# A change to a kernel

A Trainium2 kernel in raw Bass. Each change is traced through the code before it is run; then its result is given, and at the end why.

## The inputs

From the reference program:

~~~python
kernel_name = 'mk_vit_tower_cls_d1_tok_img1024_r4_aed929'
~~~

The reference program's inputs, by name, type and shape:

~~~text
x: float32 [32, 3, 96, 96]
cls_tok: float32 [1, 1, 256]
L0_tok_w: float32 [256, 768]
L0_tok_b: float32 [256]
L0_tok_cls_token: float32 [256]
L0_tok_pos: float32 [37, 256]
L0_attn_mask: int32 [2, 512]
L0_attn_Wq: float32 [256, 256]
L0_attn_Wk: float32 [256, 256]
L0_attn_Wv: float32 [256, 256]
L0_attn_gq: float32 [16]
L0_attn_bq: float32 [16]
L0_attn_gk: float32 [16]
L0_attn_bk: float32 [16]
L0_attn_Wo: float32 [256, 256]
L0_attn_bo: float32 [256]
L0_ffn_ln_gamma: float32 [256]
L0_ffn_ln_beta: float32 [256]
L0_ffn_abel_w: float32 [256, 256]
L0_ffn_abel_b: float32 [256]
L0_ffn_moe_gate_w: float32 [256, 8]
L0_ffn_moe_gate_b: float32 [8]
L0_ffn_ew1: float32 [8, 256, 512]
L0_ffn_eb1: float32 [8, 512]
L0_ffn_ew2: float32 [8, 512, 256]
L0_ffn_eb2: float32 [8, 256]
L0_ffn_gens: float32 [3, 256, 256]
L0_ffn_gc_w: float32 [512, 1]
L0_ffn_gc_b: float32 [1]
~~~

## The kernel

This version passes the check below. Parts that the changes do not touch are left out, as marked.

~~~python
from contextlib import ExitStack
import concourse.bass as bass
import numpy as np
from concourse import mybir
B, SEQ, D = 32, 38, 256
IPT = 3
T = IPT * SEQ
NT = -(-B // IPT)
TLAST = B * SEQ - (NT - 1) * T
FK = 6
NH, HD = 16, 16
VW = HD + 1
E, HID = 8, 512
NS = (2 * B * SEQ + E * 127) // 128
PW = D + E
EPS = 1e-5
NEG = -1e30
G = 3
# ... lines 19 to 31 stand in the diff
    fp32, bf16, i32, u32 = mybir.dt.float32, mybir.dt.bfloat16, mybir.dt.int32, mybir.dt.uint32
    ALU, ACT, AX = mybir.AluOpType, mybir.ActivationFunctionType, mybir.AxisListType
    ds = bass.ds
    ctx = ExitStack()
    with ctx:
        def sb(name, width, dt=fp32):
# ... lines 38 to 45 stand in the diff
        wo_sb = sb("wo_sb", 2 * D)
        w1_sb = sb("w1_sb", 2 * 2 * HID)
# ... lines 48 to 57 left out
        row_sb = sb("row_sb", NROW)
        con_sb = sb("con_sb", NCONST)
        idb_sb = sb("idb_sb", T, bf16)
        maskb_sb = sb("maskb_sb", T, bf16)
        h_sb = sb("h_sb", NT * D)
        hb_sb = sb("hb_sb", NT * D)
        h1_sb = sb("h1_sb", NT * D)
        qk_sb = sb("qk_sb", NT * 2 * D)
        v_sb = sb("v_sb", NT * NH * VW)
        stage_sb = sb("stage_sb", 2 * D)
        xT_sb = sb("xT_sb", 2 * 2 * T)
        sq_sb = sb("sq_sb", 2 * 2 * D)
        qn_sb = sb("qn_sb", 2 * 2 * D)
        p_sb = sb("p_sb", 2 * NH * T)
        pT_sb = sb("pT_sb", 2 * 4 * T)
        att_sb = sb("att_sb", 2 * D)
# ... lines 74 to 78 left out
        r1_sb = sb("r1_sb", NT)
        rr_sb = sb("rr_sb", 6 * NT)
# ... lines 81 to 86 stand in the diff
        wt_sb = sb("wt_sb", 4 * NT)
        z_sb = sb("z_sb", 4 * NT)
        nrm_sb = sb("nrm_sb", 16)
        nrmi_sb = sb("nrmi_sb", 4, i32)
# ... lines 91 to 93 left out
        y_sb = p_sb[:, E * D:E * D + G * 512]
# ... lines 95 to 110 left out
        A4 = [qk_sb[:, (6 + n) * 512:(7 + n) * 512] for n in range(G)]
        poly = [qk_sb[:, 9 * 512:10 * 512], qk_sb[:, 10 * 512:11 * 512], spare_sb[:, 0:512]]
        A4T = [spare_sb[:, 512:1024], sq_sb[:, 0:512], sq_sb[:, 512:1024]]
        A = [a_sb[:, n * 512:(n + 1) * 512] for n in range(G)]
        AT = [aT_sb[:, n * 512:(n + 1) * 512] for n in range(G)]
# ... lines 116 to 122 stand in the diff
        rt8_sb = pT_sb[:, 320:320 + 8 * E]
        ef_sb = pT_sb[:, 384:384 + NS]
        top_sb = att_sb[:, 0:NT * 8]
        stat_sb = idx_sb[:, 0:NT * 6].bitcast(fp32)
        xs_sb, xsT_sb = qn_sb[:, 0:2 * D], qn_sb[:, 2 * D:4 * D]
        ys_sb = pT_sb
        bank = [ctx.enter_context(nc.psum_tensor(f"bank{n}", [128, 512], fp32)) for n in range(8)]
        d_tok = [sem(f"d_tok{k}") for k in range(FK)]
# ... lines 131 to 139 stand in the diff
        dve_chain, pool_chain = sem("dve_chain"), sem("pool_chain")
        embedded, h_added_cr = sem("embedded"), sem("h_added_cr")
        stats1, rstd1, hb_set = sem("stats1"), sem("rstd1"), sem("hb_set")
        w_centred, xh_set, xh_turned, xT_set_cr = sem("w_centred"), sem("xh_set"), sem("xh_turned"), sem("xT_set_cr")
        qk_made, v_made, qk_squared_cr, v_kept_cr, ss_set_cr = (
            sem("qk_made"), sem("v_made"), sem("qk_squared_cr"), sem("v_kept_cr"), sem("ss_set_cr"))
        rstd_qk = sem("rstd_qk")
        qn_set, turned, evac_cr = sem("qn_set"), sem("turned"), sem("evac_cr")
        gains_set, scaled_set, affine_set, high_set, low_set, idr_set = (
            sem("gains_set"), sem("scaled_set"), sem("affine_set"), sem("high_set"), sem("low_set"), sem("idr_set"))
        scored, shifted_cr, max_set, probs_set = sem("scored"), sem("shifted_cr"), sem("max_set"), sem("probs_set")
        pv_made, rc_set, att_set_c1, wo_made, h1_added_c1 = (
            sem("pv_made"), sem("rc_set"), sem("att_set"), sem("wo_made"), sem("h1_added"))
        h1_stats, rstd2 = sem("h1_stats"), sem("rstd2")
        zs_set, z_turned, zT_set_cr, pre_made, pre_kept_cr = (
            sem("zs_set"), sem("z_turned"), sem("zT_set_cr"), sem("pre_made"), sem("pre_kept_cr"))
# ... lines 156 to 161 stand in the diff
        var_set, root_set = sem("var_set"), sem("root_set")
        z_bounded = sem("z_bounded")
        poly_set, stats_done = sem("poly_set"), sem("stats_done")
        s_made, s_kept_cr, s_turned, s_evac = sem("s_made"), sem("s_kept_cr"), sem("s_turned"), sem("s_evac")
        e_made, e_kept, e_turned, e_evac = sem("e_made"), sem("e_kept"), sem("e_turned"), sem("e_evac")
# ... lines 167 to 175 stand in the diff
            return col_sb[:, c:c + 1]
        def pairs(eng, step, n):
            with eng.Fori(0, n // 2) as i:
                step(2 * i, 0)
                step(2 * i + 1, 1)
# ... lines 181 to 192 left out
        def real(t):
            return T if t < NT - 1 else TLAST
        def last_tile(t):
            return isinstance(t, int) and t == NT - 1
        def attn_tiles(eng, step):
            step(0, 0)
            with eng.Fori(0, 3) as i:
                step(2 * i + 1, 1)
                step(2 * i + 2, 0)
# ... lines 202 to 212 stand in the diff
            for t in range(1, 4):
                sp.dma_start(patch_sb[:, t * FK * T:(t + 1) * FK * T], patches[t]).then_inc(d_patch[t], 16)
            sp.dma_start(con_sb[:, :], consts).then_inc(d_con, 16)
            sp.dma_start(wqkv_sb[:, :], w_qkv).then_inc(d_qkv, 16)
            for t in range(4, NT):
                sp.wait_ge(embedded, t - 3)
# ... lines 219 to 229 stand in the diff
            sp.dma_start(aT_sb[:, :], gens_t).then_inc(d_gen, 16)
            sp.wait_ge(scored, 2 * NT)
            sp.dma_start(wpre_sb[:, :], w_pre).then_inc(d_pre, 16)
# ... lines 233 to 268 stand in the diff
            with sp.Fori(0, NT - 1) as t:
                out_tile(t)
            sp.wait_ge(out_set, NT)
            sp.dma_start(out[(NT - 1) * T:B * SEQ, :], h1_sb[0:TLAST, (NT - 1) * D:NT * D]).then_inc(d_out, 16)
            sp.wait_ge(d_out, 16 * NT)
        @block.gpsimd
        def _(pool):
            count = [0]
            def link(ins):
                count[0] += 1
                ins.then_inc(pool_chain, 1)
                pool.wait_ge(pool_chain, count[0])
            pool.memset(zero_sb, 0.0).then_inc(zero_set, 1)
            pool.memset(half_sb[:, :], -0.5).then_inc(half_set, 1)
            pool.memset(v_sb[:, :], 1.0).then_inc(half_set, 1)
            pool.wait_ge(half_set, 2)
            pool.wait_ge(zero_set, 1)
            for s in range(2):
                k0 = (24 * s + 8) * T
                pool.tensor_copy(qkT_sb[:, k0:k0 + 16 * T], zero_sb[:, 0:1].broadcast_to([128, 16 * T])).then_inc(k_cleared, 1)
# ... lines 289 to 338 left out
            pool.partition_all_reduce(nrm_sb[:, 7:8], nrm_sb[:, 6:7], 128, bass.bass_isa.ReduceOp.max).then_inc(n_max, 1)
            pool_step(8, 0)
            def rstd_pair(a, b, count):
# ... lines 342 to 352 left out
                link(pool.tensor_scalar(R[2], R[2], -1.0, None, ALU.mult))
                link(pool.tensor_tensor(R[3], m2, R[0], ALU.mult))
                link(pool.tensor_scalar(R[3], R[3], -1.0, None, ALU.mult))
# ... lines 356 to 382 stand in the diff
            act.dma_start(col_sb[:, :], cols).then_inc(d_con, 16)
            act.sem_inc(xT_set_cr, 2)
            act.sem_inc(qk_squared_cr, 2)
            act.sem_inc(evac_cr, 2)
            act.sem_inc(zT_set_cr, 2)
            act.sem_inc(gelu_cr, 2)
            def keep_xT(t, s):
                act.wait_ge(xh_turned, t + 1)
                nc.scalar.activation(xT_sb[:, s * 2 * T:(s + 1) * 2 * T], bank[s][:, 0:2 * T], ACT.Copy).then_inc(xT_set_cr, 1)
            def qkv_step(t, s, more=True):
# ... lines 393 to 397 left out
                nc.scalar.activation(sq_sb[0:T, s * 2 * D:(s + 1) * 2 * D], bank[4 + s][0:T, :], ACT.Square).then_inc(qk_squared_cr, 1)
# ... lines 399 to 466 left out
            def stage_z(t, s):
                nc.scalar.activation(stage_sb[0:T, s * D:(s + 1) * D], h1_sb[0:T, ds(t * D, D)], ACT.Identity,
                                     scale=rr_sb[0:T, ds(NT + t, 1)], bias=rr_sb[0:T, ds(2 * NT + t, 1)]).then_inc(zs_set, 1)
# ... lines 470 to 489 left out
            nc.scalar.activation(wt_sb[0:T, NT:2 * NT], wt_sb[0:T, 0:NT], ACT.Exp).then_inc(ratio_set, 1)
            act.wait_ge(pre_kept_cr, NT + 2)
            nc.scalar.activation(h1_sb[0:T, :].rearrange("p (t d) -> p t d", d=D),
                                 v_sb[0:T, 0:NT * PW].rearrange("p (t d) -> p t d", d=PW)[:, :, 0:D], ACT.Gelu).then_inc(abel_set, 1)
            x = 0
            for dst, b0 in ((A2, 5), (A3, 2), (A4, 5)):
                for n in range(G):
# ... lines 497 to 511 stand in the diff
                    last = nc.scalar.activation(xsT_sb[:, (2 * s + c) * 128:(2 * s + c + 1) * 128], bank[1][:, c * 128:(c + 1) * 128],
                                                ACT.Identity, scale=col(C_GAM + c), bias=col(C_BET + c))
# ... lines 514 to 516 left out
            def gelu(j, s, e):
                for c in range(4):
                    if c % 2 == 0:
                        act.wait_ge(hid_made, 2 * j + c // 2 + 1)
# ... lines 521 to 523 left out
                last.then_inc(gelu_cr, 1)
            def slot_step(j, s):
                keep_xsT(j + 2, s)
                gelu(j + 1, 1 - s, expert_of(j + 1))
            act.wait_ge(experts_set, 1)
# ... lines 529 to 546 stand in the diff
                nc.scalar.activation(xT_sb[:, s * 2 * T:(s + 1) * 2 * T], bank[s][:, 0:2 * T], ACT.Copy).then_inc(moeT_set, 1)
            def gate_exp(t):
                n = real(t)
# ... lines 550 to 564 stand in the diff
            def link(ins):
                count[0] += 1
                ins.then_inc(dve_chain, 1)
                dve.wait_ge(dve_chain, count[0])
            for s_ in (h_added_cr, v_kept_cr, ss_set_cr, shifted_cr, pre_kept_cr, ys_set_cr):
                dve.sem_inc(s_, 2)
            dve.sem_inc(s_kept_cr, G)
            dve.sem_inc(att_set_c1, 1)
            dve.sem_inc(h1_added_c1, 1)
# ... lines 574 to 577 left out
            nc.vector.tensor_copy(maskb_sb[0:T, :], con_sb[0:T, K_MASK:K_MASK + T]).then_inc(consts_set, 1)
            link(nc.vector.tensor_tensor(row_sb[0:T, R_BASE:R_BASE + D], row_sb[0:T, R_BASE:R_BASE + D], row_sb[0:T, R_POS:R_POS + D], ALU.add))
            def stats(src, t):
                nc.vector.bn_stats(stat_sb[0:T, ds(6 * t, 6)], src[0:T, ds(t * D, D)]).then_inc(stats_done, 1)
# ... lines 582 to 643 left out
            def norm_qk(t, s):
# ... lines 645 to 648 left out
                nc.vector.tensor_tensor(qn_sb[0:T, s * 2 * D:(s + 1) * 2 * D].rearrange("p (g d) -> p g d", d=HD),
                                        qk_sb[0:T, ds(t * 2 * D, 2 * D)].rearrange("p (g d) -> p g d", d=HD), r, ALU.mult).then_inc(qn_set, 1)
            def low(t, s):
                dve.wait_ge(high_set, t + 1)
                nc.vector.tensor_tensor(parts(s, 0, 1), normed(s, 0), parts(s, 0, 0), ALU.subtract).then_inc(low_set, 1)
            pairs(dve, qkv_step, EARLY)
            variance(0)
            for t in range(EARLY, NT):
# ... lines 657 to 660 left out
                    norm_qk(1, 1)
                elif t in (6, 8):
# ... lines 663 to 669 stand in the diff
                    dve.wait_ge(scored, 2 * t + hf + 1)
                    for b in range(2):
# ... lines 672 to 718 left out
            def scale_generators():
# ... lines 720 to 730 left out
                for m in (a_sb, aT_sb[:, :]):
                    nc.vector.tensor_scalar(m, m, nrm_sb[:, 12:13], None, ALU.mult).then_inc(n_scaled, 1)
# ... lines 733 to 738 left out
            stats(h1_sb, NT - 1)
            aggregate(mv2_sb, 8, NT, NT, h1_stats)
            dve.wait_ge(rstd2, 1)
# ... lines 742 to 748 stand in the diff
                nc.vector.tensor_tensor(v_sb[0:T, ds(t * PW, PW)], bank[2 + s][0:T, 0:PW], row_sb[0:T, R_PRE:R_PRE + PW],
                                        ALU.add).then_inc(pre_kept_cr, 1)
            pairs(dve, pre_step, NT - 1)
            pre_step(NT - 1, 0)
            dve.wait_ge(pre_kept_cr, NT + 2)
            for t in range(NT):
                nc.vector.max(top_sb[0:T, t * 8:(t + 1) * 8], v_sb[0:T, t * PW + D:(t + 1) * PW]).then_inc(top_set, 1)
            for t in range(NT):
                dve.wait_ge(top_set, t + 1)
                nc.vector.max_index(idx_sb[0:T, t * 8:(t + 1) * 8], top_sb[0:T, t * 8:(t + 1) * 8],
                                    v_sb[0:T, t * PW + D:(t + 1) * PW]).then_inc(idx_set, 1)
# ... lines 760 to 762 left out
            nc.vector.tensor_tensor(wt_sb[0:T, 0:NT], top3[:, :, 1], top3[:, :, 0], ALU.subtract).then_inc(gap_set, 1)
            L = E * NT
            S = [rt_sb[0:T, n * L:(n + 1) * L] for n in range(8)]
# ... lines 766 to 775 left out
            nc.vector.tensor_tensor(S[2], S[0], S[1], ALU.add).then_inc(onehot_set, 1)
# ... lines 777 to 785 left out
            link(nc.vector.tensor_tensor_scan(q[1], con_sb[0:T, K_ONE:K_ONE + E], q[0], 0.0, ALU.mult, ALU.add))
            link(nc.vector.tensor_tensor(q[2], q[1], q[0], ALU.subtract))
            link(nc.vector.tensor_scalar(q[3], q[2], 128.0, None, ALU.mult))
# ... lines 789 to 797 stand in the diff
            link(nc.vector.tensor_reduce(ef_sb[0:T], cmp_sb[0:T].rearrange("p (j e) -> p j e", e=E), AX.X, ALU.add))
            nc.vector.tensor_scalar(ei_sb[0:T, :], ef_sb[0:T], -1.0, None, ALU.add).then_inc(experts_set, 1)
# ... lines 800 to 802 left out
            nc.vector.tensor_tensor(wt_sb[0:T, 3 * NT:4 * NT], wt_sb[0:T, NT:2 * NT], wt_sb[0:T, 2 * NT:3 * NT],
                                    ALU.mult).then_inc(resid_set, 1)
# ... lines 805 to 808 left out
            eye = con_sb[:, K_ID:K_ID + 128]
# ... lines 810 to 816 left out
            for n in range(G):
                dve.wait_ge(x_kept, 2 * G + n + 1)
# ... lines 819 to 829 left out
            for n in range(G):
                stt(Y[n], A2[n], c[2], A[n])
# ... lines 832 to 848 stand in the diff
                return dve.value_load(ei_sb[0:1, ds(j, 1)], min_val=0, max_val=E - 1)
# ... lines 850 to 906 stand in the diff
                pe.wait_ge(d_patch[slot], 16 * (turn + 1))
                pe.wait_ge(h_added_cr, t + 1)
# ... lines 909 to 1047 left out
            def rank():
                pe.wait_ge(onehot_set, 1)
                L = E * NT
# ... lines 1051 to 1053 left out
            def product(dst, xT, y):
                for m in range(2):
                    for k in range(2):
                        last = nc.tensor.matmul(dst[:, m * D:(m + 1) * D], xT[:, k * D + m * 128:k * D + (m + 1) * 128],
                                                y[:, k * D:(k + 1) * D], start=(k == 0), stop=(k == 1))
                return last
            def turn_square(dst, x):
                for m in range(2):
                    for k in range(2):
                        last = nc.tensor.transpose(dst[:, k * D + m * 128:k * D + (m + 1) * 128],
                                                   x[:, m * D + k * 128:m * D + (k + 1) * 128], ident)
                return last
            pe.wait_ge(n_scaled, 2)
            for n in range(G):
                product(bank[5 + n], AT[n], A[n]).then_inc(x_made, 1)
# ... lines 1069 to 1071 left out
            for n in range(G):
                pe.wait_ge(x_kept, n + 1)
                product(bank[2 + n], AT[n], A2[n]).then_inc(x_made, 1)
# ... lines 1075 to 1086 stand in the diff
                    pe.wait_ge(poly_set, G * m + n + 1)
# ... lines 1088 to 1100 stand in the diff
            def turn_xs(j, s, turn):
                pe.wait_ge(d_xs[s], 16 * (turn + 1))
# ... lines 1103 to 1105 left out
                last.then_inc(xs_turned, 1)
            def expert_of(j):
                return pe.value_load(ei_sb[0:1, ds(j, 1)], min_val=0, max_val=E - 1)
            def hidden(j, s, turn):
                pe.wait_ge(xsT_set, j + 1)
                pe.wait_ge(d_w1[s], 16 * (turn + 1))
                pe.wait_ge(gelu_cr, j + 1)
                for c in range(4):
# ... lines 1114 to 1117 left out
                    if c % 2 == 1:
                        last.then_inc(hid_made, 1)
            def project(j, s, e):
                pe.wait_ge(gelu_cr, j + 3)
                pe.wait_ge(ys_set_cr, j + 1)
                for k in range(4):
                    last = nc.tensor.matmul(bank[6 + s][:, 0:D], hidT_sb[:, s * HID + k * 128:s * HID + (k + 1) * 128],
                                            w2_sb[:, ds(e * 4 * D + k * D, D)], start=(k == 0), stop=(k == 3))
                last.then_inc(ys_made, 1)
# ... lines 1127 to 1133 stand in the diff
                project(2 * i, 0, e[0])
# ... lines 1135 to 1173 stand in the diff
def _rows_to_partitions(a):
    a = np.asarray(a)
# ... lines 1176 to 1178 left out
def _constants():
    con = np.zeros((128, NCONST), np.float32)
    p = np.arange(128)
    con[:, K_ID:K_ID + 128] = np.eye(128)
    q, m = np.meshgrid(np.arange(T), np.arange(T), indexing="ij")
# ... lines 1184 to 1190 stand in the diff
def kernel(x, cls_tok, L0_tok_w, L0_tok_b, L0_tok_cls_token, L0_tok_pos, L0_attn_mask, L0_attn_Wq, L0_attn_Wk, L0_attn_Wv,
           L0_attn_gq, L0_attn_bq, L0_attn_gk, L0_attn_bk, L0_attn_Wo, L0_attn_bo, L0_ffn_ln_gamma, L0_ffn_ln_beta,
# ... lines 1193 to 1201 left out
    tok = np.zeros((NT * IPT, SEQ, C * P * P), f32)
    tok[:B, 2:] = patches
    tok = tok.reshape(NT, T, FK, 128).transpose(0, 3, 2, 1).reshape(NT, 128, FK * T)
# ... lines 1205 to 1210 stand in the diff
        r = n * SEQ
        rows[r, R_BASE:R_BASE + D] = np.asarray(cls_tok).reshape(D)
# ... lines 1213 to 1242 left out
~~~

## The check

Each version is built for the chip and then run in the instruction-level simulator with its race detector on. The run must end, and the outputs must be finite and agree with the reference within bounds. A version can fail by a data race, a semaphore race, a deadlock, NaN or inf, wrong values, a read of memory that it has not written, or a refusal by the build. The simulator fills memory that was never written with NaN and refuses most reads of bytes that still belong to an earlier tile.

## Change 1, to the kernel above

~~~diff
--- before.py
+++ after.py
@@ -19,13 +19,16 @@
 SQUARINGS = 4
 THETA = 1.7
 EXPM_LIMIT = 3.925724783138660 * 2.0 ** 17
-C_GAM, C_BET, C_B1 = 0, 2, 4
-NCOL = 4 + E * HID // 128
+C_GAM, C_BET, C_GW, C_B1 = 0, 2, 4, 6
+NCOL = 6 + E * HID // 128
 R_BASE, R_POS, R_BO, R_PRE, R_GW, R_GCB = 0, D, 2 * D, 3 * D, 3 * D + PW, 5 * D + PW
 R_QK = R_GCB + 1
 NROW = R_QK + 4 * HD
-K_ID, K_MASK, K_LOW, K_ONE, K_IOTA, K_INV, K_SEG = 0, 128, 256, 384, 512, 544, 566
-NCONST = 654
+K_ID, K_MASK, K_LOW, K_ONE, K_IOTA, K_INV, K_SEG = 0, 128, 256, 384, 512, 640, 662
+K_TILE, K_CHOICE, K_ROW, K_DUMP = 750, 772, 794, 795
+NCONST = 796
+NPART = 4
+Y_ROWS = 2 * NT * T + 128
 def vit_kernel(nc, patches, w_tok, w_qkv, w_o, w_pre, w1, w2, b2, gens, gens_t,
                cols, rows, consts, out):
     f32r = mybir.dt.float32r
@@ -38,8 +41,8 @@
             return ctx.enter_context(nc.sbuf_tensor(name, [128, width], dt))
         def sem(name):
             return ctx.enter_context(nc.semaphore(name))
-        xs_dram = nc.dram_tensor("xs_rows", (NS * 128, D), fp32, kind="Internal").ap()
-        ys_dram = nc.dram_tensor("ys_rows", (NS * 128, D), fp32, kind="Internal").ap()
+        z_dram = nc.dram_tensor("z_rows", (NT * T, D), fp32, kind="Internal").ap()
+        y_dram = nc.dram_tensor("y_rows", (Y_ROWS, D), fp32, kind="Internal").ap()
         patch_sb = sb("patch_sb", 4 * FK * T)
         wtok_sb = sb("wtok_sb", FK * D)
         wqkv_sb = sb("wqkv_sb", 2 * 3 * D)
@@ -81,6 +84,14 @@
         mx_sb = sb("mx_sb", NH)
         rc_sb = sb("rc_sb", NH)
         idx_sb = sb("idx_sb", NT * 8, u32)
+        place_sb = sb("place_sb", 4 * NT)
+        onep_sb = sb("onep_sb", 2 * NT * 128, bf16)
+        four_sb = sb("four_sb", 2 * NT * NPART * NS, bf16)
+        m_sb = sb("m_sb", NPART * NS)
+        gidx_sb = sb("gidx_sb", NS, u32)
+        sidx_sb = sb("sidx_sb", NS, u32)
+        diag_sb = sb("diag_sb", 2 * NT * T)
+        ywide_sb = sb("ywide_sb", 2 * (D + 2))
         rti_sb = sb("rti_sb", E, i32)
         ei_sb = sb("ei_sb", NS, i32)
         slot_sb = sb("slot_sb", 2 * NT, i32)
@@ -116,7 +127,7 @@
         Y = [y_sb[:, n * 512:(n + 1) * 512] for n in range(G)]
         YT = [yT_sb[:, n * 512:(n + 1) * 512] for n in range(G)]
         hidT_sb = sq_sb
-        zero_sb = h1_sb[:, 0:NS * D // 4]
+        zero_sb = h1_sb[:, 0:1]
         rt_sb = sq_sb[:, 0:8 * E * NT]
         cmp_sb = pT_sb[:, 0:NS * E]
         wc_sb = pT_sb[:, 256:256 + 4 * NH]
@@ -131,9 +142,9 @@
         d_con, d_qkv, d_w, d_exp = sem("d_con"), sem("d_qkv"), sem("d_w"), sem("d_exp")
         d_pre, low_k_set, k_cleared = sem("d_pre"), sem("low_k_set"), sem("k_cleared")
         d_patch = [sem(f"d_patch{n}") for n in range(4)]
-        d_zero, d_b, d_gen, d_scat = sem("d_zero"), sem("d_b"), sem("d_gen"), sem("d_scat")
+        d_b, d_gen, d_z = sem("d_b"), sem("d_gen"), sem("d_z")
         d_xs = [sem("d_xs0"), sem("d_xs1")]
-        d_ys_c1 = [sem("d_ys0_c1"), sem("d_ys1_c1")]
+        d_ys = [sem("d_ys0"), sem("d_ys1")]
         d_gather = [sem(f"d_gather{n}") for n in range(NT)]
         d_out = sem("d_out")
         consts_set, zero_set, half_set = sem("consts_set"), sem("zero_set"), sem("half_set")
@@ -156,6 +167,9 @@
         top_set, idx_set, abel_set = sem("top_set"), sem("idx_set"), sem("abel_set")
         onehot_set, ranked, slots_set, experts_set = sem("onehot_set"), sem("ranked"), sem("slots_set"), sem("experts_set")
         gap_set, ratio_set, resid_set, abelw_set = sem("gap_set"), sem("ratio_set"), sem("resid_set"), sem("abelw_set")
+        zrow_set, hit_set, spread_set, m_made, m_kept, where_set = (
+            sem("zrow_set"), sem("hit_set"), sem("spread_set"), sem("m_made"), sem("m_kept"), sem("where_set"))
+        placed, onep_set, diag_set, e_widened = sem("placed"), sem("onep_set"), sem("diag_set"), sem("e_widened")
         n_part, n_max, n_scaled, v_staged = sem("n_part"), sem("n_max"), sem("n_scaled"), sem("v_staged")
         x_made, x_kept, x_turned, x_evac, p_made, y_set = (
             sem("x_made"), sem("x_kept"), sem("x_turned"), sem("x_evac"), sem("p_made"), sem("y_set"))
@@ -167,9 +181,8 @@
         xs_turned, xsT_set, hid_made, gelu_cr = sem("xs_turned"), sem("xsT_set"), sem("hid_made"), sem("gelu_cr")
         d_w1 = [sem("d_w1_0"), sem("d_w1_1")]
         ys_made, ys_set_cr = sem("ys_made"), sem("ys_set_cr")
-        m1_set, moe_set, moe_turned, moeT_set, rot_made, rot_kept, z_set = (
-            sem("m1_set"), sem("moe_set"), sem("moe_turned"), sem("moeT_set"), sem("rot_made"), sem("rot_kept"), sem("z_set"))
-        gexp_set, gate_set, diff_set, out_set = sem("gexp_set"), sem("gate_set"), sem("diff_set"), sem("out_set")
+        moe_turned, moeT_set, rot_made, rot_kept = sem("moe_turned"), sem("moeT_set"), sem("rot_made"), sem("rot_kept")
+        gexp_set, out_set = sem("gexp_set"), sem("out_set")
         ident = con_sb[:, K_ID:K_ID + 128]
         identT = con_sb[0:T, K_ID:K_ID + T]
         def col(c):
@@ -202,11 +215,10 @@
             for t in range(7, NT):
                 step(t, t % 2)
         EARLY = 4
+        LOOPED = NS - 10
         block = ctx.enter_context(nc.Block())
         @block.sync
         def _(sp):
-            sp.sem_inc(d_ys_c1[0], 16)
-            sp.sem_inc(d_ys_c1[1], 16)
             sp.dma_start(patch_sb[:, 0:FK * T], patches[0]).then_inc(d_patch[0], 16)
             for k in range(FK):
                 sp.dma_start(wtok_sb[:, k * D:(k + 1) * D], w_tok[:, k * D:(k + 1) * D]).then_inc(d_tok[k], 16)
@@ -219,11 +231,6 @@
                 s = t % 4
                 sp.dma_start(patch_sb[:, s * FK * T:(s + 1) * FK * T], patches[t]).then_inc(d_patch[s], 16)
             sp.dma_start(wo_sb[:, :], w_o).then_inc(d_w, 16)
-            sp.wait_ge(zero_set, 1)
-            zview = xs_dram.rearrange("(p a) d -> p (a d)", p=128)
-            ZW = NS * D // 4
-            for n in range(4):
-                sp.dma_start(zview[:, n * ZW:(n + 1) * ZW], zero_sb).then_inc(d_zero, 16)
             sp.wait_ge(embedded, NT)
             sp.dma_start(a_sb, gens).then_inc(d_gen, 16)
             sp.wait_ge(v_made, NT)
@@ -233,36 +240,29 @@
             sp.dma_start(w2_sb[:, :], w2).then_inc(d_exp, 16)
             sp.wait_ge(h1_added_c1, NT + 1)
             sp.dma_start(b2_sb, b2.broadcast_to([128, E * D])).then_inc(d_b, 16)
-            def load(j, s):
-                sp.dma_start(xs_sb[:, s * D:(s + 1) * D], xs_dram[ds(j * 128, 128), :]).then_inc(d_xs[s], 16)
+            for t in range(NT):
+                sp.wait_ge(zrow_set, t + 1)
+                sp.dma_start(z_dram[t * T:(t + 1) * T, :], h_sb[0:T, t * D:(t + 1) * D]).then_inc(d_z, 16)
             def load_w1(j, s):
                 e = sp.value_load(ei_sb[0:1, ds(j, 1)], min_val=0, max_val=E - 1)
                 sp.dma_start(w1_sb[:, s * 2 * HID:(s + 1) * 2 * HID], w1[:, ds(e * 2 * HID, 2 * HID)]).then_inc(d_w1[s], 16)
-            def store(j, s):
-                sp.wait_ge(ys_set_cr, j + 3)
-                sp.dma_start(ys_dram[ds(j * 128, 128), :], ys_sb[:, s * D:(s + 1) * D]).then_inc(d_ys_c1[s], 16)
             def slot_step(j, s):
-                sp.wait_ge(xs_turned, j + 3)
-                load(j + 4, s)
                 sp.wait_ge(hid_made, 2 * j + 4)
                 load_w1(j + 3, 1 - s)
-                store(j, s)
             sp.wait_ge(experts_set, 1)
             load_w1(0, 0)
             load_w1(1, 1)
-            sp.wait_ge(d_scat, 16 * 2 * NT)
-            load(0, 0)
-            load(1, 1)
-            for j in range(2):
-                sp.wait_ge(xs_turned, j + 1)
-                load(j + 2, j)
             sp.wait_ge(hid_made, 2)
             load_w1(2, 0)
             pairs(sp, slot_step, NS - 4)
-            sp.wait_ge(hid_made, 2 * (NS - 4) + 4)
-            load_w1(NS - 1, 1)
-            for j in range(NS - 4, NS):
-                store(j, j % 2)
+            slot_step(NS - 4, 0)
+            sp.wait_ge(d_ys[0], 16 * (NS // 2))
+            sp.wait_ge(d_ys[1], 16 * (NS // 2))
+            y3 = y_dram[0:2 * NT * T, :].rearrange("(c r) d -> r c d", c=2)
+            for t in range(NT):
+                n = real(t)
+                sp.dma_start(qk_sb[0:n, t * 2 * D:(t + 1) * 2 * D].rearrange("p (c d) -> p c d", c=2),
+                             y3[t * T:t * T + n, :, :]).then_inc(d_gather[t], 16)
             def out_tile(t):
                 sp.wait_ge(out_set, t + 1)
                 sp.dma_start(out[ds(t * T, T), :], h1_sb[0:T, ds(t * D, D)]).then_inc(d_out, 16)
@@ -356,27 +356,57 @@
                 pool.tensor_scalar(R[4], R[0], 1.0, None, ALU.add).then_inc(rstd2, 1)
             rstd_pair(0, 8, 8)
             rstd_pair(8, NT, NT)
-            pool.wait_ge(d_zero, 16 * 4)
-            pool.wait_ge(slots_set, 2)
-            for t in range(NT):
-                n = T if t < NT - 1 else TLAST
-                for c in range(2):
-                    pool.indirect_dma_start(
-                        out=xs_dram, out_offset=bass.IndirectOffsetOnAxis(ap=slot_sb[0:n, c * NT + t:c * NT + t + 1].bitcast(u32), axis=0),
-                        in_=h_sb[0:n, t * D:(t + 1) * D], in_offset=None).then_inc(d_scat, 16)
             pool.wait_ge(abel_set, 1)
-            pool.wait_ge(resid_set, 1)
             ab3 = h1_sb[0:T, :].rearrange("p (t d) -> p t d", d=D)
             hb3 = hb_sb[0:T, :].rearrange("p (t d) -> p t d", d=D)
             pool.tensor_tensor(hb3, hb3, ab3, ALU.add).then_inc(abelw_set, 1)
-            pool.wait_ge(d_ys_c1[0], 16 * (NS // 2 + 1))
-            pool.wait_ge(d_ys_c1[1], 16 * (NS // 2 + 1))
-            for t in range(NT):
-                n = T if t < NT - 1 else TLAST
-                for c in range(2):
-                    pool.indirect_dma_start(
-                        out=qk_sb[0:n, (c * NT + t) * D:(c * NT + t + 1) * D], out_offset=None, in_=ys_dram,
-                        in_offset=bass.IndirectOffsetOnAxis(ap=slot_sb[0:n, c * NT + t:c * NT + t + 1].bitcast(u32), axis=0)).then_inc(d_gather[t], 16)
+            A_ = 2 * NT
+            four = four_sb[0:T, :].rearrange("p (a k j) -> p a k j", k=NPART, j=NS)
+            hit = four[:, :, 2, :]
+            pool.wait_ge(hit_set, 1)
+            for k, v in ((0, K_TILE), (3, K_CHOICE)):
+                pool.tensor_tensor(four[:, :, k, :], hit, con_sb[0:T, v:v + A_].unsqueeze(2).broadcast_to([T, A_, NS]),
+                                   ALU.mult).then_inc(spread_set, 1)
+            pool.tensor_tensor(four[:, :, 1, :], hit, con_sb[0:T, K_ROW:K_ROW + 1].unsqueeze(2).broadcast_to([T, A_, NS]),
+                               ALU.mult).then_inc(spread_set, 1)
+            M = [m_sb[:, k * NS:(k + 1) * NS] for k in range(NPART)]
+            pool.wait_ge(m_kept, 1)
+            link(pool.tensor_scalar(M[0], M[0], float(T), None, ALU.mult))
+            link(pool.tensor_tensor(M[0], M[0], M[1], ALU.add))
+            pool.tensor_copy(gidx_sb[:, :], M[0]).then_inc(where_set, 1)
+            link(pool.tensor_scalar(M[3], M[3], float(NT * T), None, ALU.mult))
+            link(pool.tensor_tensor(M[3], M[3], M[0], ALU.add))
+            dump = con_sb[:, K_DUMP:K_DUMP + 1].broadcast_to([128, NS])
+            link(pool.tensor_tensor(M[2], M[2], dump, ALU.mult))
+            link(pool.tensor_tensor(M[3], M[3], M[2], ALU.subtract))
+            link(pool.tensor_tensor(M[3], M[3], dump, ALU.add))
+            pool.tensor_copy(sidx_sb[:, :], M[3]).then_inc(where_set, 1)
+            def gather(j, s):
+                pool.indirect_dma_start(
+                    out=xs_sb[:, s * D:(s + 1) * D], out_offset=None, in_=z_dram,
+                    in_offset=bass.IndirectOffsetOnAxis(ap=gidx_sb[:, j:j + 1], axis=0)).then_inc(d_xs[s], 16)
+            def scatter(j, s):
+                pool.wait_ge(ys_set_cr, j + 3)
+                pool.indirect_dma_start(
+                    out=y_dram, out_offset=bass.IndirectOffsetOnAxis(ap=sidx_sb[:, j:j + 1], axis=0),
+                    in_=ys_sb[:, s * D:(s + 1) * D], in_offset=None).then_inc(d_ys[s], 16)
+            pool.wait_ge(where_set, 1)
+            pool.wait_ge(d_z, 16 * NT)
+            gather(0, 0)
+            gather(1, 1)
+            for j in range(2):
+                pool.wait_ge(xs_turned, j + 1)
+                gather(j + 2, j)
+            pool.wait_ge(resid_set, 1)
+            pool.wait_ge(where_set, 2)
+            for j in range(NS):
+                if j + 4 < NS:
+                    pool.wait_ge(xs_turned, j + 3)
+                    gather(j + 4, j % 2)
+                scatter(j, j % 2)
+                if j < 2 * NT:
+                    pool.tensor_scalar(diag_sb[0:T, j * T:(j + 1) * T], con_sb[0:T, K_ID:K_ID + T],
+                                       wt_sb[0:T, 2 * NT + j:2 * NT + j + 1], None, ALU.mult).then_inc(diag_set, 1)
         @block.scalar
         def _(act):
             act.dma_start(row_sb[:, :], rows).then_inc(d_con, 16)
@@ -497,15 +527,20 @@
                     x += 1
                     act.wait_ge(x_made, x)
                     nc.scalar.activation(dst[n], bank[b0 + n][:, :], ACT.Copy).then_inc(x_kept, 1)
-            act.wait_ge(slots_set, 2)
+            act.wait_ge(placed, 1)
             for n in range(G):
                 act.wait_ge(x_turned, n + 1)
-                nc.scalar.activation(A4T[n], bank[n % 2][:, :], ACT.Copy).then_inc(x_evac, 1)
+                nc.scalar.activation(A4T[n], bank[5 + n][:, :], ACT.Copy).then_inc(x_evac, 1)
             squarings = act.value_load(nrmi_sb[0:1, 2:3], min_val=SQUARINGS, max_val=20)
-            with act.Fori(0, squarings) as j:
+            def keep_YT(j):
                 for n in range(G):
                     act.wait_ge(s_turned, 3 * j + n + 1)
                     nc.scalar.activation(YT[n], bank[n][:, :], ACT.Copy).then_inc(s_evac, 1)
+            keep_YT(0)
+            act.wait_ge(m_made, 1)
+            nc.scalar.activation(m_sb[:, :], bank[3][:, 0:NPART * NS], ACT.Copy).then_inc(m_kept, 1)
+            with act.Fori(1, squarings) as j:
+                keep_YT(j)
             def keep_xsT(j, s):
                 act.wait_ge(xs_turned, j + 1)
                 for c in range(2):
@@ -529,18 +564,14 @@
             keep_xsT(0, 0)
             keep_xsT(1, 1)
             gelu(0, 0, expert_of(0))
-            pairs(act, slot_step, NS - 2)
+            pairs(act, slot_step, LOOPED)
+            for j in range(LOOPED, NS - 2):
+                slot_step(j, j % 2)
+                if j in (LOOPED + 1, LOOPED + 5):
+                    n = (j - LOOPED) // 4
+                    act.wait_ge(e_turned, n + 1)
+                    nc.scalar.activation(YT[n], bank[0][:, :], ACT.Copy).then_inc(e_evac, 1)
             gelu(NS - 1, 1, expert_of(NS - 1))
-            for n in range(2):
-                act.wait_ge(e_turned, n + 1)
-                nc.scalar.activation(YT[n], bank[4 + 2 * n][:, :], ACT.Copy).then_inc(e_evac, 1)
-            def weigh(t):
-                n, s = real(t), t % 2
-                act.wait_ge(d_gather[t], 32)
-                if t >= 2:
-                    act.wait_ge(moe_set, t - 1)
-                nc.scalar.activation(sq_sb[0:n, s * D:(s + 1) * D], qk_sb[0:n, t * D:(t + 1) * D], ACT.Copy,
-                                     scale=wt_sb[0:n, 2 * NT + t:2 * NT + t + 1]).then_inc(m1_set, 1)
             def keep_moeT(t):
                 s = t % 2
                 act.wait_ge(moe_turned, t + 1)
@@ -550,15 +581,11 @@
                 act.wait_ge(z_bounded, t + 1)
                 nc.scalar.activation(z_sb[0:n, 2 * NT + t:2 * NT + t + 1], z_sb[0:n, NT + t:NT + t + 1], ACT.Exp,
                                      scale=-1.0).then_inc(gexp_set, 1)
-            weigh(0)
-            weigh(1)
+            keep_moeT(0)
             for t in range(NT):
-                keep_moeT(t)
-                if t + 2 < NT:
-                    weigh(t + 2)
-                if t >= 1:
-                    gate_exp(t - 1)
-            gate_exp(NT - 1)
+                if t + 1 < NT:
+                    keep_moeT(t + 1)
+                gate_exp(t)
         @block.vector
         def _(dve):
             count = [0]
@@ -663,7 +690,6 @@
                     low(t // 2 - 3, t // 2 - 3)
                     norm_qk(t // 2 - 1, t // 2 - 3)
             variance(1)
-            dve.wait_ge(d_zero, 16 * 4)
             dve.wait_ge(hb_set, 1)
             def shift(t, s):
                 for hf in range(2):
@@ -742,7 +768,7 @@
             def pre_step(t, s):
                 h1 = h1_sb[0:T, ds(t * D, D)]
                 nc.vector.tensor_scalar(h_sb[0:T, ds(t * D, D)], h1, mv2_sb[0:T, ds(2 * t, 1)], rr_sb[0:T, ds(NT + t, 1)],
-                                        ALU.subtract, ALU.mult)
+                                        ALU.subtract, ALU.mult).then_inc(zrow_set, 1)
                 nc.vector.tensor_scalar(hb_sb[0:T, ds(t * D, D)], h1, rr_sb[0:T, ds(4 * NT + t, 1)], rr_sb[0:T, ds(3 * NT + t, 1)],
                                         ALU.mult, ALU.add)
                 dve.wait_ge(pre_made, t + 1)
@@ -789,9 +815,14 @@
             link(nc.vector.tensor_tensor(et(S[5]), et(S[5]), q[3].unsqueeze(2).broadcast_to([T, E, NT]), ALU.add))
             for c in range(2):
                 link(nc.vector.tensor_tensor(S[6], S[5], S[c], ALU.mult))
-                link(nc.vector.tensor_reduce(S[7][:, 0:NT], S[6].rearrange("p (e t) -> p t e", e=E), AX.X, ALU.add))
-                nc.vector.tensor_copy(slot_sb[0:T, c * NT:(c + 1) * NT], S[7][:, 0:NT]).then_inc(slots_set, 1)
-                dve.wait_ge(slots_set, c + 1)
+                link(nc.vector.tensor_reduce(S[7][:, c * NT:(c + 1) * NT], S[6].rearrange("p (e t) -> p t e", e=E), AX.X, ALU.add))
+            A_ = 2 * NT
+            jf, pf = place_sb[0:T, 0:A_], place_sb[0:T, A_:2 * A_]
+            link(nc.vector.tensor_copy(slot_sb[0:T, :], S[7][:, 0:A_]))
+            link(nc.vector.tensor_scalar(slot_sb[0:T, :], slot_sb[0:T, :], 7, None, ALU.logical_shift_right))
+            link(nc.vector.tensor_copy(jf, slot_sb[0:T, :]))
+            nc.vector.scalar_tensor_tensor(out=pf, in0=jf, scalar=-128.0, in1=S[7][:, 0:A_], op0=ALU.mult, op1=ALU.add).then_inc(placed, 1)
+            dve.wait_ge(placed, 1)
             link(nc.vector.tensor_tensor(cmp_sb[0:T].rearrange("p (j e) -> p j e", e=E),
                                          con_sb[0:T, K_IOTA:K_IOTA + NS].unsqueeze(2).broadcast_to([T, NS, E]),
                                          q[2].unsqueeze(1).broadcast_to([T, NS, E]), ALU.is_ge))
@@ -832,17 +863,26 @@
                 stt(Y[n], A3[n], c[3], Y[n])
                 dve.wait_ge(p_made, G + n + 1)
                 nc.vector.tensor_tensor(Y[n], Y[n], bank[5 + n][:, :], ALU.add).then_inc(y_set, 1)
+            iota_j, iota_p = con_sb[0:T, K_IOTA:K_IOTA + NS], con_sb[0:T, K_IOTA:K_IOTA + 128]
+            hit = four_sb[0:T, :].rearrange("p (a k j) -> p a k j", k=NPART, j=NS)[:, :, 2, :]
+            nc.vector.tensor_tensor(hit, iota_j.unsqueeze(1).broadcast_to([T, A_, NS]), jf.unsqueeze(2).broadcast_to([T, A_, NS]),
+                                    ALU.is_equal).then_inc(hit_set, 1)
+            nc.vector.tensor_tensor(onep_sb[0:T, :].rearrange("p (a m) -> p a m", m=128), iota_p.unsqueeze(1).broadcast_to([T, A_, 128]),
+                                    pf.unsqueeze(2).broadcast_to([T, A_, 128]), ALU.is_equal).then_inc(onep_set, 1)
+            def square(j):
+                for n in range(G):
+                    dve.wait_ge(s_made, 3 * j + n + 1)
+                    nc.vector.scalar_tensor_tensor(out=Y[n], in0=Y[n], scalar=2.0, in1=bank[5 + n][:, :],
+                                                   op0=ALU.mult, op1=ALU.add).then_inc(s_kept_cr, 1)
+            dve.wait_ge(y_set, G)
+            squarings = dve.value_load(nrmi_sb[0:1, 2:3], min_val=SQUARINGS, max_val=20)
+            square(0)
+            with dve.Fori(1, squarings) as j:
+                square(j)
             dve.wait_ge(abel_set, 1)
             for t in range(NT):
                 link(nc.vector.tensor_tensor_reduce(att_sb[0:T, 0:D], h1_sb[0:T, t * D:(t + 1) * D], row_sb[0:T, R_GW:R_GW + D],
                                                     1.0, row_sb[0:T, R_GCB:R_GCB + 1], ALU.mult, ALU.add, z_sb[0:T, t:t + 1]))
-            dve.wait_ge(y_set, G)
-            squarings = dve.value_load(nrmi_sb[0:1, 2:3], min_val=SQUARINGS, max_val=20)
-            with dve.Fori(0, squarings) as j:
-                for n in range(G):
-                    dve.wait_ge(s_made, 3 * j + n + 1)
-                    nc.vector.scalar_tensor_tensor(out=Y[n], in0=Y[n], scalar=2.0, in1=bank[5 + n][:, :],
-                                                   op0=ALU.mult, op1=ALU.add).then_inc(s_kept_cr, 1)
             dve.wait_ge(d_b, 16)
             dve.wait_ge(experts_set, 1)
             def expert_of(j):
@@ -850,57 +890,55 @@
             def slot_step(j, s, turn):
                 e = expert_of(j)
                 dve.wait_ge(ys_made, j + 1)
-                dve.wait_ge(d_ys_c1[s], 16 * turn + 16)
+                if turn is not None:
+                    dve.wait_ge(d_ys[s], 16 * turn)
                 nc.vector.tensor_tensor(ys_sb[:, s * D:(s + 1) * D], bank[6 + s][:, 0:D], b2_sb[:, ds(e * D, D)],
                                         ALU.add).then_inc(ys_set_cr, 1)
-            with dve.Fori(0, NS // 2) as i:
+            yw3 = ywide_sb[:, :].rearrange("p (k c) -> p k c", k=2)
+            def second():
+                dve.wait_ge(e_made, 1)
+                link(nc.vector.tensor_tensor(Y[0], Y[0], Y[1], ALU.add))
+                nc.vector.tensor_tensor(Y[0], Y[0], bank[0][:, :], ALU.add).then_inc(e_kept, 1)
+                dve.wait_ge(e_kept, 1)
+            def third():
+                dve.wait_ge(e_made, 2)
+                link(nc.vector.tensor_tensor(Y[0], Y[0], Y[2], ALU.add))
+                link(nc.vector.tensor_tensor(yw3[:, :, 0:D], Y[0].rearrange("p (k d) -> p k d", k=2),
+                                             bank[0][:, :].rearrange("p (k d) -> p k d", k=2), ALU.add))
+                for k in range(2):
+                    diagonal = yw3[:, k, k * 128:(k + 1) * 128]
+                    link(nc.vector.tensor_tensor(diagonal, diagonal, eye, ALU.add))
+                for k in range(2):
+                    nc.vector.tensor_tensor_reduce(att_sb[:, 0:D], yw3[:, k, 0:D], row_sb[:, R_GW + D:R_GW + 2 * D], 1.0, 0.0,
+                                                   ALU.mult, ALU.add, yw3[:, k, D:D + 1]).then_inc(e_widened, 1)
+                    dve.wait_ge(e_widened, k + 1)
+            for s in range(2):
+                slot_step(s, s, None)
+            with dve.Fori(1, LOOPED // 2) as i:
                 slot_step(2 * i, 0, i)
                 slot_step(2 * i + 1, 1, i)
-            for n in range(2):
-                dve.wait_ge(e_made, n + 1)
-                link(nc.vector.tensor_tensor(Y[0], Y[0], Y[n + 1], ALU.add))
-                nc.vector.tensor_tensor(Y[0], Y[0], bank[5 + 2 * n][:, :], ALU.add).then_inc(e_kept, 1)
-                dve.wait_ge(e_kept, n + 1)
-            def combine(t):
-                n, s, r = real(t), t % 2, t % 4
-                dve.wait_ge(m1_set, t + 1)
-                if t >= 4:
-                    dve.wait_ge(moe_turned, t - 3)
-                nc.vector.scalar_tensor_tensor(out=qn_sb[0:n, r * D:(r + 1) * D], in0=qk_sb[0:n, (NT + t) * D:(NT + t + 1) * D],
-                                               scalar=wt_sb[0:n, 3 * NT + t:3 * NT + t + 1], in1=sq_sb[0:n, s * D:(s + 1) * D],
-                                               op0=ALU.mult, op1=ALU.add).then_inc(moe_set, 1)
+            for j in range(LOOPED, NS):
+                slot_step(j, j % 2, j // 2)
+                if j == LOOPED + 3:
+                    second()
+                if j == LOOPED + 7:
+                    third()
             def rotated(t):
                 n, s = real(t), t % 2
+                mo, zt = v_sb[0:n, t * D:(t + 1) * D], z_sb[0:n, NT + t:NT + t + 1]
+                g = z_sb[0:n, 3 * NT + t:3 * NT + t + 1]
                 dve.wait_ge(rot_made, t + 1)
-                mo, r = v_sb[0:n, t * D:(t + 1) * D], t % 4
-                nc.vector.tensor_tensor(mo, bank[2 + s][0:n, 0:D], qn_sb[0:n, r * D:(r + 1) * D], ALU.add).then_inc(rot_kept, 1)
-                dve.wait_ge(rot_kept, t + 1)
-                nc.vector.tensor_tensor_reduce(att_sb[0:n, s * D:(s + 1) * D], mo, row_sb[0:n, R_GW + D:R_GW + 2 * D], 1.0,
-                                               z_sb[0:n, t:t + 1], ALU.mult, ALU.add, z_sb[0:n, NT + t:NT + t + 1]).then_inc(z_set, 1)
-                dve.wait_ge(z_set, t + 1)
-                nc.vector.tensor_scalar(z_sb[0:n, NT + t:NT + t + 1], z_sb[0:n, NT + t:NT + t + 1], -87.0, None,
-                                        ALU.max).then_inc(z_bounded, 1)
-            def result(t):
-                n = real(t)
-                mo, o = v_sb[0:n, t * D:(t + 1) * D], h1_sb[0:n, t * D:(t + 1) * D]
-                g = z_sb[0:n, 3 * NT + t:3 * NT + t + 1]
-                nc.vector.tensor_tensor(mo, mo, o, ALU.subtract).then_inc(diff_set, 1)
+                nc.vector.tensor_scalar(zt, bank[2 + s][0:n, D:D + 1], z_sb[0:n, t:t + 1], -87.0, ALU.add, ALU.max).then_inc(z_bounded, 1)
+                nc.vector.tensor_tensor(mo, bank[2 + s][0:n, 0:D], h1_sb[0:n, t * D:(t + 1) * D], ALU.subtract).then_inc(rot_kept, 1)
                 dve.wait_ge(gexp_set, t + 1)
                 link(nc.vector.tensor_scalar(g, z_sb[0:n, 2 * NT + t:2 * NT + t + 1], 1.0, None, ALU.add))
                 link(nc.vector.reciprocal(g, g))
-                dve.wait_ge(diff_set, t + 1)
-                nc.vector.scalar_tensor_tensor(out=o, in0=mo, scalar=g, in1=hb_sb[0:n, t * D:(t + 1) * D],
+                dve.wait_ge(rot_kept, t + 1)
+                nc.vector.scalar_tensor_tensor(out=h1_sb[0:n, t * D:(t + 1) * D], in0=mo, scalar=g, in1=hb_sb[0:n, t * D:(t + 1) * D],
                                                op0=ALU.mult, op1=ALU.add).then_inc(out_set, 1)
             dve.wait_ge(abelw_set, 1)
-            combine(0)
-            combine(1)
             for t in range(NT):
                 rotated(t)
-                if t + 2 < NT:
-                    combine(t + 2)
-                if t >= 1:
-                    result(t - 1)
-            result(NT - 1)
         @block.tensor
         def _(pe):
             def embed(t, slot, turn):
@@ -1075,12 +1113,9 @@
             for n in range(G):
                 pe.wait_ge(x_kept, G + n + 1)
                 product(bank[5 + n], AT[n], A3[n]).then_inc(x_made, 1)
-            pe.wait_ge(slots_set, 2)
             for n in range(G):
                 pe.wait_ge(x_kept, 2 * G + n + 1)
-                if n == 2:
-                    pe.wait_ge(x_evac, 1)
-                turn_square(bank[n % 2], A4[n]).then_inc(x_turned, 1)
+                turn_square(bank[5 + n], A4[n]).then_inc(x_turned, 1)
             for m in range(2):
                 for n in range(G):
                     pe.wait_ge(x_evac, n + 1)
@@ -1088,13 +1123,25 @@
                     product(bank[(2, 5)[m] + n], A4T[n], poly[n]).then_inc(p_made, 1)
             pe.wait_ge(y_set, G)
             squarings = pe.value_load(nrmi_sb[0:1, 2:3], min_val=SQUARINGS, max_val=20)
-            with pe.Fori(0, squarings) as j:
+            def square(j):
                 for n in range(G):
                     pe.wait_ge(s_kept_cr, 3 * j + n + 1)
                     turn_square(bank[n], Y[n]).then_inc(s_turned, 1)
                 for n in range(G):
                     pe.wait_ge(s_evac, 3 * j + n + 1)
                     product(bank[5 + n], YT[n], Y[n]).then_inc(s_made, 1)
+            def invert():
+                pe.wait_ge(onep_set, 1)
+                pe.wait_ge(spread_set, 3)
+                for a in range(2 * NT):
+                    n = real(a % NT)
+                    last = nc.tensor.matmul(bank[3][:, 0:NPART * NS], onep_sb[0:n, a * 128:(a + 1) * 128],
+                                            four_sb[0:n, a * NPART * NS:(a + 1) * NPART * NS], start=(a == 0), stop=(a == 2 * NT - 1))
+                last.then_inc(m_made, 1)
+            square(0)
+            invert()
+            with pe.Fori(1, squarings) as j:
+                square(j)
             pe.wait_ge(d_exp, 16)
             pe.wait_ge(experts_set, 1)
             pe.wait_ge(s_kept_cr, 3 * squarings + G)
@@ -1127,7 +1174,7 @@
             turn_xs(0, 0, 0)
             hidden(0, 0, 0)
             turn_xs(1, 1, 0)
-            with pe.Fori(0, NS // 2 - 1) as i:
+            def pair(i):
                 e = [expert_of(2 * i + n) for n in range(2)]
                 turn_xs(2 * i + 2, 0, i + 1)
                 hidden(2 * i + 1, 1, i)
@@ -1135,39 +1182,49 @@
                 turn_xs(2 * i + 3, 1, i + 1)
                 hidden(2 * i + 2, 0, i + 1)
                 project(2 * i + 1, 1, e[1])
+            def multiply(n):
+                pe.wait_ge(e_evac, n + 1)
+                product(bank[0], YT[n], Y[n + 1]).then_inc(e_made, 1)
+            with pe.Fori(0, LOOPED // 2) as i:
+                pair(i)
+            pair(LOOPED // 2)
+            turn_square(bank[0], Y[0]).then_inc(e_turned, 1)
+            pair(LOOPED // 2 + 1)
+            multiply(0)
+            pair(LOOPED // 2 + 2)
+            pe.wait_ge(e_kept, 1)
+            turn_square(bank[0], Y[0]).then_inc(e_turned, 1)
+            pair(LOOPED // 2 + 3)
+            multiply(1)
             e = [expert_of(NS - 2 + n) for n in range(2)]
             hidden(NS - 1, 1, NS // 2 - 1)
             project(NS - 2, 0, e[0])
             project(NS - 1, 1, e[1])
-            pe.wait_ge(gelu_cr, NS + 2)
-            pe.wait_ge(ys_set_cr, NS + 2)
-            for n in range(2):
-                if n:
-                    pe.wait_ge(e_kept, n)
-                turn_square(bank[4 + 2 * n], Y[0]).then_inc(e_turned, 1)
-                pe.wait_ge(e_evac, n + 1)
-                product(bank[5 + 2 * n], YT[n], Y[n + 1]).then_inc(e_made, 1)
-            pe.wait_ge(e_kept, 2)
+            pe.wait_ge(diag_set, 2 * NT)
             def turn_moe(t):
-                n, s, r = (T if t < NT - 1 else TLAST), t % 2, t % 4
-                pe.wait_ge(moe_set, t + 1)
+                n, s = real(t), t % 2
+                pe.wait_ge(d_gather[t], 16)
                 if t >= 2:
                     pe.wait_ge(moeT_set, t - 1)
                 for c in range(2):
-                    last = nc.tensor.transpose(bank[s][:, c * T:c * T + n], qn_sb[0:n, r * D + c * 128:r * D + (c + 1) * 128], con_sb[0:n, K_ID:K_ID + n])
+                    for k in range(2):
+                        last = nc.tensor.matmul(bank[s][:, c * T:c * T + n], qk_sb[0:n, (2 * t + k) * D + c * 128:(2 * t + k) * D + (c + 1) * 128],
+                                                diag_sb[0:n, (k * NT + t) * T:(k * NT + t) * T + n], start=(k == 0), stop=(k == 1))
                 last.then_inc(moe_turned, 1)
             def rotate(t):
-                n, s = (T if t < NT - 1 else TLAST), t % 2
+                n, s = real(t), t % 2
                 pe.wait_ge(moeT_set, t + 1)
                 if t >= 2:
                     pe.wait_ge(rot_kept, t - 1)
                 for k in range(2):
-                    last = nc.tensor.matmul(bank[2 + s][0:n, 0:D], xT_sb[:, (2 * s + k) * T:(2 * s + k) * T + n],
-                                            y_sb[:, k * D:(k + 1) * D], start=(k == 0), stop=(k == 1))
+                    last = nc.tensor.matmul(bank[2 + s][0:n, 0:D + 1], xT_sb[:, (2 * s + k) * T:(2 * s + k) * T + n],
+                                            ywide_sb[:, k * (D + 2):k * (D + 2) + D + 1], start=(k == 0), stop=(k == 1))
                 last.then_inc(rot_made, 1)
             turn_moe(0)
             turn_moe(1)
             for t in range(NT):
+                if t == 0:
+                    pe.wait_ge(e_widened, 2)
                 rotate(t)
                 if t + 2 < NT:
                     turn_moe(t + 2)
@@ -1184,7 +1241,11 @@
     con[:T, K_MASK:K_MASK + T] = np.where((q // SEQ == m // SEQ) & (m <= q), 0.0, NEG)
     con[:, K_LOW:K_LOW + 128] = p[:, None] < p[None, :]
     con[:, K_ONE:K_ONE + 128] = 1.0
-    con[:, K_IOTA:K_IOTA + 32] = np.arange(32)
+    con[:, K_IOTA:K_IOTA + 128] = np.arange(128)
+    con[:, K_TILE:K_TILE + 2 * NT] = np.arange(2 * NT) % NT
+    con[:, K_CHOICE:K_CHOICE + 2 * NT] = np.arange(2 * NT) // NT
+    con[:, K_ROW] = p
+    con[:, K_DUMP] = 2 * NT * T + p
     con[TLAST:, K_INV + NT - 1] = 100.0
     con[:, K_SEG:K_SEG + E * NT] = (np.arange(E * NT) % NT != 0)
     return con
@@ -1205,6 +1266,7 @@
     cols = np.zeros((128, NCOL), f32)
     cols[:, C_GAM:C_GAM + 2] = np.asarray(L0_ffn_ln_gamma).reshape(2, 128).T
     cols[:, C_BET:C_BET + 2] = np.asarray(L0_ffn_ln_beta).reshape(2, 128).T
+    cols[:, C_GW:C_GW + 2] = np.asarray(L0_ffn_gc_w).reshape(2 * D)[D:].reshape(2, 128).T
     cols[:, C_B1:] = np.asarray(L0_ffn_eb1).reshape(E * HID // 128, 128).T
     rows = np.zeros((128, NROW), f32)
     for n in range(IPT):
~~~

### Trace

1. The diff in order, with NT=11, T=114, TLAST=76, NS=26, LOOPED=16, NPART*NS=104.
- Constants: the `cols` and `con` layouts shift; `K_TILE, K_CHOICE, K_ROW, K_DUMP` are added.
- DRAM: `xs_rows` and `ys_rows` become `z_rows` (1254 rows) and `y_rows` (2636 rows).
- SBUF: `place, onep, four, m, gidx, sidx, diag, ywide` are added; `zero_sb` becomes one column.
- Semaphores: `d_zero`, `d_scat`, `m1_set`, `moe_set` and others go; `d_z, d_ys, placed, where_set` and others arrive.
- SP: stores z rows, loads w1, and gathers y with plain DMAs.
- Pool: builds indices, gathers xs, scatters ys, makes diagonals.
- ACT, DVE, PE: turned A4 moves to banks 5-7, `invert` uses bank 3, the e-stage moves into the expert loop on bank 0, and the tail is rewritten.
- Host: new constant columns.

2. Layout. `K_IOTA`=512 takes 128 columns up to 640; `K_INV` takes 22 up to 662; `K_SEG` takes 88 up to 750; two runs of 22 reach 794; two single columns reach 796. Nothing overlaps. `C_GW` is filled, and the changed code never reads it; `C_B1`=6 moves together with `NCOL`.

3. Space. New buffers per partition: 176+5632+4576+416+104+104+10032+2064 = 23104 bytes, plus 568 for `con_sb`. The allocations at lines 48 to 57 and 74 to 78 are left out, so no total can be formed. This stays a residual risk.

4. Does anything still need a wide `zero_sb`? The remaining use is `zero_sb[:, 0:1].broadcast_to(...)`, after `pool.wait_ge(zero_set, 1)`. The four SP zero copies and their `d_zero` waits are both gone. No consumer is left.

5. Slot arithmetic. `S[7][:, 0:22]` fits in L=88. A slot below 3328 is copied to int32, shifted right by 7, copied back as j, and pf = slot - 128j. Each step is linked, and `placed` is waited for. `four_sb` holds 1, tile ≤10, row ≤113 and choice ≤1, all exact in bf16. `invert` contracts real rows only (n=114, or 76 when a%11=10), so padding tokens do not enter. The output is 128 by 104 in bank 3, 416 bytes.

6. Indices. M0 = 114*tile+row. M3 = 1254*choice + M0 - dump*M2 + dump. For a filled place this is the y row, at most 2507. For an empty place M0=0, so z row 0 is gathered and the result goes to row 2508+p, at most 2635 < 2636. Both are in bounds, and finite data is read.

7. Who orders these bytes? DVE writes hit, then `hit_set`; Pool writes the other three planes, `spread_set` 3; PE waits for that and for `onep_set`. ACT copies bank 3 after `m_made`, and Pool waits for `m_kept`. Could PE reuse bank 3 before ACT's copy? PE waits for `s_evac` of the second squaring, which ACT issues after the copy; ACT is strict FIFO and at least 4 squarings run. Ordered.

8. Banks for A4. ACT copies bank 5+n into A4 and increments `x_kept`; PE waits for 2G+n+1 and transposes into the same bank. ACT evacuates it, and `x_evac` n+1 precedes the second `p_made` product there. The removed `slots_set` wait protected banks 0 and 1. Their next writer is `square(0)`, behind `y_set`, which DVE reaches after its slot work. `A4T` overwrites `rt_sb` after `placed`, past the last S[7] read. No collision.

9. z rows. `pre_step` writes all 114 partitions, `zrow_set` t+1 gates each store, and Pool waits for `d_z` 176 before gathering. The full count means the data has landed, by the Trainium skill's page on DMA: Bandwidth & Descriptors.

10. Gather and scatter by hand.
- j=0: gathers 0 to 3 are issued; `xs_turned` 3 (tile 2 turned) frees slot 0 for gather 4; scatter 0 waits for `ys_set_cr` 3, which is 2 initial plus slot 0.
- j=12: gather 16 needs tile 14 turned, and its data came from the gather issued at trip 10.
- j=21: gather 25 waits for 24. Later trips only scatter.
- DVE at j=16 waits for `d_ys[0]` 128, the eight even scatters 0 to 14. Each parity has one scatter in flight, so counts are not ambiguous. SP waits for 208 on each, 13 scatters. w1: trip 22 waits for 48 and loads 25 into half 1.

11. Can two scatters write the same DRAM bytes? Empty places of tiles j and j+1 at one partition p both target row 2508+p. Scatter j+2 follows scatter j through `d_ys`, but nothing makes scatter j+1 wait for scatter j. Unused tail tiles make this overlap real. The Trainium skill's DMA page says that two DMAs on one queue are not ordered. The dump rows are never read: SP reads `y_dram[0:2 * NT * T, :]`. Values are unharmed; whether the detector resolves indirect rows is not shown. The old 22 indirect scatters into `xs_dram` had disjoint rows, so they do not settle it. Left open as the leading risk.

12. E-stage, checked for a cycle. PE runs pairs 0 to 8, turns Y[0] into bank 0, and runs pair 9, where `project(19)` needs `ys_set_cr` 20 (slot 17). `multiply(0)` needs `e_evac` 1, which ACT gives after `slot_step(17)`. DVE enters `second` after slot 19; `e_made` 1 does not depend on slot 20. Pair 10's `project(21)` needs slot 19, already done. PE waits for `e_kept` 1 and turns again; ACT evacuates after trip 21. Pair 11's `project(23)` needs slot 21, `multiply(1)` follows, and DVE enters `third` after slot 23. The last projects need slots 22 and 23. No cycle. Expert transposes are evacuated from bank 1; hidden's banks are left out.

13. `ywide`: two chunks of 258, identity added on `k*128`, and the gate product in column 256. This equals the old rotation plus x, and its dot with the gate row. It reads `row_sb` on 128 partitions; the host lines that fill `R_GW` are left out. Column 257 is unread, since the matmul reads D+1=257 columns.

14. Tail. Rows `y3[t*T:t*T+n]` fill qk columns 512t with both choices. `diag_sb` block k*11+t uses weight column 22+k*11+t, so the four matmuls transpose and weigh. Does `turn_moe(0)` hit bank 0 while `third` reads it? `d_gather[0]` follows scatter 25, which follows slot 25, after `third` on DVE. Closed. For t=10, ACT copies columns beyond 76 that earlier tiles wrote. `rotate(t)` waits for `rot_kept` t-1, issued after the gate read of the same bank. `keep_moeT(t)` follows `rotate(t-2)` through `moe_turned`. `h1` is read before `out_set`, and `rot_kept` is waited for.

15. Operands. Pool touches SBUF only. The bf16 matmul has bf16 on both sides. The gate's `tensor_scalar` takes one PSUM tensor, a pointer and an immediate.

16. No printed line gives a certain failure. The dump rows are the riskiest new access. For them only `d_ys` per parity and the absence of a reader help, and neighbouring scatters remain unordered. SBUF space ranks second. The remaining chains close, including bank 0, which `d_gather` protects. The forecast is a pass with real doubt.

Verdict before the run: it passes the check (chance of passing: 66 in 100).

### Result

The version failed with a data race.

~~~text
RaceCondition: Single-core race (core 0)
WRITE(y_rows) without proper synchronization with prior op WRITE(y_rows) that updates d_ys1 to 192, but this WRITE only waited on d_ys1 >= 176. Both are SDMA packets (numbered per (queue, engine) ring, over the whole run, in the order their producers registered them): prior is packet #49 on SWDGE queue 0 (qPoolDynamic) engine 8; current is packet #50 on SWDGE queue 0 (qPoolDynamic) engine 8: same ring (engine 8), but no packet from #49 up to (not including) #50 carries DMB or WB, and a bit on the later packet itself orders nothing before it. Remedy: DMB or WB on the earlier packet (or one betw [cut]
Prior Instruction I-694 :  PL DMACopy out=[dt.float32@y_rows_set:[[256, 2636], [1, 256]]] in=[dt.float32@pT_sb_set+256:[[912, 128], [1, 256]], dt.uint32@sidx_sb_set+23:[[26, 128], [1, 1]], R[Pool_last_index_692]] queue=qPoolDynamic mode=Copy oob_is_err=True cce_op=AluOpType.bypass single_packet=False ant_dge_precooked=False  update:S[d_ys1]+=16
Current Instruction I-698 :  PL DMACopy out=[dt.float32@y_rows_set:[[256, 2636], [1, 256]]] in=[dt.float32@pT_sb_set:[[912, 128], [1, 256]], dt.uint32@sidx_sb_set+24:[[26, 128], [1, 1]], R[Pool_last_index_696]] queue=qPoolDynamic mode=Copy oob_is_err=True cce_op=AluOpType.bypass single_packet=False ant_dge_precooked=False  update:S[d_ys0]+=16
~~~

## Trying a fix

Step 11 found it. I-694 scatters with `sidx_sb` column 23 and takes d_ys1 to 192; I-698 follows with column 24, ordered only behind d_ys1 >= 176. Pool must wait for the preceding scatter's full count, which covers every neighbouring pair without new constants.

~~~diff
--- before.py
+++ after.py
@@ -388,4 +388,6 @@
             def scatter(j, s):
                 pool.wait_ge(ys_set_cr, j + 3)
+                if j > 0:
+                    pool.wait_ge(d_ys[1 - s], 16 * ((j + 1) // 2))
                 pool.indirect_dma_start(
                     out=y_dram, out_offset=bass.IndirectOffsetOnAxis(ap=sidx_sb[:, j:j + 1], axis=0),
~~~

Before scatter 24 Pool waits for `d_ys[1]` 192, the twelve odd scatters 1 to 23; before scatter 25 it waits for `d_ys[0]` 208, the thirteen even ones. Each count includes only scatters already issued, and the next increment of that semaphore comes after the wait, so neither a deadlock nor a semaphore race is added. No space is used. A fault in the rewritten tail, which the stop at scatter 24 hid, is the remaining risk. Chance of passing: 83 in 100.

The patched version passed the check.

The run confirms that ordering each scatter behind the preceding one removes the reported race, and that the stop at scatter 24 hid no second failure; the patched version was not run on a chip. "ordered only behind d_ys1 >= 176" is too narrow: slot 24's add also waits for `d_ys[0]` 192. The patch cures the fault but gives up the overlap of neighbouring scatters, even with disjoint rows, and holds Pool's later gathers and diagonals. Separate `K_DUMP` rows per slot are another place.

## Why change 1 failed

To pass this check, two DMA writes to the same DRAM bytes need an order between them, here a completion wait, whether or not anything reads those bytes. Scatters 23 and 24 both sent empty places to the dump rows without such a wait. The Trainium skill's page DMA: Bandwidth & Descriptors gives the rule: neither a shared queue nor a shared engine orders them.

Before the change the scatters into `xs_dram` named distinct slots, and the stores into `ys_dram` wrote separate blocks of 128 rows, so no order among them was needed.

On a chip the unordered writes would be real, but `y3` reads only `y_dram[0:2 * NT * T, :]`. By the code, no output depends on them.

The trace in hindsight. Step 11 worked out the collision: "nothing makes scatter j+1 wait for scatter j". It then set this against "The dump rows are never read" and an unknown of the detector, and left it open. Step 16 repeated that the absence of a reader helps and forecast a pass. The stated check fails a version for a data race, and a missing reader answers only the question of wrong values.

The printed code sufficed to reject the ordering: the dump row has no term in j, and the per-parity `d_ys` waits link no neighbours. Whether two neighbours have empty places at one partition depends on the routing, which the code does not restrict. The 2432 real rows fill 19 tiles' worth of the 26, so 896 places are empty in every run, but the number alone does not place them in neighbouring slots. The report names scatters 23 and 24 although the same waits stand between earlier neighbours, which fits rows that first collide near the tail.

Step 3 left out 8 bytes for the two extra `cols` columns, which changes nothing. The counts in step 10 hold.

To carry over. When indirect scatters on alternating semaphores send padding to shared dump rows, check that the rows differ between every two scatters that can be in flight, or that a completion wait stands between them. That nobody reads those rows protects the values, not the race check.
